# A change to a kernel

A Trainium2 kernel in raw Bass. Each change is traced through the code before it is run; then its result is given, and at the end why.

## The inputs

The reference program's inputs, by name, type and shape:

~~~text
L0_attn_a_x: float32 [4, 512, 128]
L0_attn_a_Wk: float32 [64, 128]
L0_attn_a_Wv: float32 [64, 128]
L0_attn_a_Wq: float32 [64, 128]
L0_attn_a_fast_alpha: float32 []
L0_attn_a_slow_alpha: float32 []
L0_attn_a_nm_w1: float32 [128, 64]
L0_attn_a_nm_b1: float32 [128]
L0_attn_a_nm_w2: float32 [64, 128]
L0_attn_a_nm_b2: float32 [64]
L0_attn_a_ir_w1: float32 [64, 128]
L0_attn_a_ir_b1: float32 [64]
L0_attn_a_ir_w2: float32 [1, 64]
L0_attn_a_ir_b2: float32 [1]
L0_attn_a_pw: float32 [3, 128]
L0_attn_a_Wo: float32 [128, 64]
L0_attn_a_norm_w: float32 [64]
L0_attn_b_wq: float32 [128, 1024]
L0_attn_b_wk: float32 [128, 1024]
L0_attn_b_wv: float32 [128, 1024]
L0_attn_b_wo: float32 [1024, 128]
L0_attn_b_proj: float32 [64, 64]
L0_attn_b_w1: float32 [128, 512]
L0_attn_b_b1: float32 [512]
L0_attn_b_w2: float32 [512, 128]
L0_attn_b_b2: float32 [128]
L0_attn_b_g1: float32 [128]
L0_attn_b_beta1: float32 [128]
L0_attn_b_g2: float32 [128]
L0_attn_b_beta2: float32 [128]
L0_ffn_w_gate: float32 [352, 128]
L0_ffn_w_up: float32 [352, 128]
L0_ffn_w_down: float32 [128, 352]
~~~

## The kernel

This version passes the check below. Parts that the changes do not touch are left out, as marked.

~~~python
import math
from contextlib import ExitStack
import numpy as np
import concourse.bass as bass
from concourse import mybir
F32 = mybir.dt.float32
I32 = mybir.dt.int32
ALU = mybir.AluOpType
ACT = mybir.ActivationFunctionType
AX = mybir.AxisListType.X
B, S, D = 4, 512, 128
P = 128
NT = S // P
NQ = 2
TT = NQ * NT
HB = P // 2
DS = 64
NF = 352
NBLK = 16
NH, DH = 16, 64
NP = NH // 2
DV = DH + 1
# ... lines 23 to 28 stand in the diff
SURPRISE = math.log(0.7 / 0.3)
# ... lines 30 to 39 left out
def spread(x, axis, n):
    dims = [list(d) for d in x.ap]
    return bass.AP(tensor=x.tensor, offset=x.offset, ap=dims[:axis] + [[0, n]] + dims[axis:])
# ... lines 43 to 49 left out
def build_program(nc, x_in, pack, gate_up, alphas, out):
    ctx = ExitStack()
    with ctx:
        def sb(name, shape):
            return ctx.enter_context(nc.sbuf_tensor(name, shape, F32))
# ... lines 55 to 58 left out
        for key, cols in PACKS.items():
            rows = DS if key == "m" else P
            packed[key] = sb(f"w_{key}", [rows, sum(n for _, n in cols)])
            at = 0
# ... lines 63 to 75 left out
        decay_d = sb("decay_d", [P, 2, P])
# ... lines 77 to 81 left out
        X = sb("X", [P, TT, D])
        XB = sb("XB", [P, TT, D])
        Y = sb("Y", [P, TT, D])
        YT = sb("YT", [P, TT * P])
        big = sb("big", [P, TT, D])
        big2 = sb("big2", [P, TT, D])
        bst = sb("bst", [P, TT, 6])
# ... lines 89 to 95 stand in the diff
        rn = sb("rn", [P, 2 * TT])
        gn = sb("gn", [P, TT * P])
# ... lines 98 to 105 left out
        R = sb("R", [P, TT, 2, P])
        LAT = sb("LAT", [P, TT, 4, P])
        LXc = sb("LXc", [P, TT, 2, P])
        LTb = sb("LTb", [P, TT, 2, P])
        LBD = sb("LBD", [P, TT, 2, P])
# ... lines 111 to 119 left out
        u2 = sb("u2", [P, TT])
# ... lines 121 to 123 left out
        drow = sb("drow", [1, TT * P])
# ... lines 125 to 147 stand in the diff
        KN = flatT[:, 0:2 * S].rearrange("p (a k) -> p a k", a=2)
# ... lines 149 to 155 stand in the diff
        ATT = gn[:, 0:S]
        PS = ctx.enter_context(nc.psum_tensor("PS", [P, 8, 512], F32))
        def bank(k):
            return PS[:, k, :]
# ... lines 160 to 162 left out
        s_setd, s_setp, s_seta, s_setc = sem("s_setd"), sem("s_setp"), sem("s_seta"), sem("s_setc")
# ... lines 164 to 177 stand in the diff
        assert last - first == len(names) - 1
# ... lines 179 to 181 left out
        def end_turn(eng, name):
            eng.sem_inc(done, 1)
# ... lines 184 to 190 stand in the diff
        @block.sync
        def _(sp):
            for j in range(2):
                sp.dma_start(pows[:, j, P + 1:P + 2], alphas[j].to_broadcast([P, 1]), allow_slow_non_contiguous=True).then_inc(s_al, 16)
# ... lines 195 to 215 left out
            with sp.Fori(0, B // NQ) as i:
# ... lines 217 to 219 left out
                to = turns(out)[bass.ds(i, 1)].rearrange("a b (c p) d -> p (a b c) d", p=P)
# ... lines 221 to 227 left out
        def quantise(eng, step, src, dst, rows):
            n = src.shape[-1]
            nb = n // NBLK
            blocks = src.rearrange("p (b k) -> p b k", k=NBLK)
            a, b_, m = qa[0:rows, 0:n], qb_[0:rows, 0:n], qm[0:rows, 0:n]
            mx, sc, rc = (qs[k][0:rows, 0:nb] for k in ("max", "sc", "rc"))
            step(eng.tensor_reduce(mx, blocks, AX, ALU.max, apply_absolute_value=True))
            step(eng.tensor_scalar(sc, mx, 1.0 / 6.0, 1e-12, ALU.mult, ALU.max))
            step(eng.reciprocal(rc, sc))
            step(eng.tensor_tensor(a.rearrange("p (b k) -> p b k", k=NBLK), blocks, spread(rc, 2, NBLK), ALU.mult))
            step(eng.tensor_scalar(m.bitcast(I32), a.bitcast(I32), 0x7F800000, None, ALU.bitwise_and))
            step(eng.tensor_scalar(m, m, 1.0, 1.5 * 2 ** 22, ALU.max, ALU.mult))
            step(eng.scalar_tensor_tensor(b_, a, 1.0 - 2.0 ** -24, m, ALU.mult, ALU.add))
# ... lines 241 to 252 stand in the diff
            for k in range(1, 7):
# ... lines 254 to 274 left out
            v.tensor_tensor(decay_d[:], decay_t[:, 0:4:2, :], spread(w["diag"], 1, 2), ALU.mult).then_inc(s_setd, 1)
            v.wait_ge(s_setp, 3)
            v.tensor_copy(wq_p, PS[:, 4:6, :].rearrange("p a n -> p (a n)")).then_inc(s_qkw, 1)
# ... lines 278 to 306 stand in the diff
                step(v.tensor_reduce(ss[:], big[:].rearrange("p c (s k) -> p (c s) k", s=2), AX, ALU.add))
                v.tensor_scalar(ss[:], ss[:], 1e-24, None, ALU.max).then_inc(e["kq_ss"], 1)
                pw = kqv[:, :, 3 * DS:3 * DS + 3]
                step(v.tensor_reduce(pmax[:], pw, AX, ALU.max))
                v.tensor_tensor(pexp[:], pw, spread(pmax[:], 2, 3), ALU.subtract).then_inc(e["pw_ready"], 1)
                v.wait_ge(e["kq_rn"], 1)
                step(v.tensor_tensor(kqk[:, :, 0:2, :], kq, spread(rn[:].rearrange("p (c s) -> p c s", s=2), 3, DS), ALU.mult))
                for q in range(NQ):
                    v.wait_ge(e["nu_psum"], q + 1)
                    bk = bank(2 + 2 * q)
                    v.tensor_scalar(seq(ug, q), bk[:, NT * DS:NT * DS + NT], w["irb2"], 0.0, ALU.add, ALU.is_gt)
                    step(v.tensor_tensor(seq(nu, q), bk[:, 0:NT * DS].rearrange("p (c k) -> p c k", k=DS), spread(w["nmb2"], 1, NT), ALU.add))
                v.tensor_tensor(kqk[:, :, 2, :], kqk[:, :, 0, :], spread(ug[:], 2, DS), ALU.mult).then_inc(e["gates_ready"], 1)
                for n in range(TT):
# ... lines 321 to 333 stand in the diff
                        pr = bank(n)[:, 0:2 * P].rearrange("p (m k) -> p m k", m=2)
                        if k:
# ... lines 336 to 342 stand in the diff
                                                      w["diag"][:, h * HB:(h + 1) * HB].unsqueeze(1).to_broadcast([P, 2, HB]), ALU.mult)
                        ins.then_inc(e["lv_dve"], 1)
                for n in range(TT):
                    v.wait_ge(e["lv_dve"], (LEVELS - 1) * TT + n + 1)
# ... lines 347 to 388 left out
                step(v.tensor_reduce(u2[:], t64[:], AX, ALU.add))
                v.tensor_scalar(u2[:], u2[:], 1.0 / (1.0 + 1e-6), SURPRISE, ALU.mult, ALU.is_gt).then_inc(e["u2_ready"], 1)
# ... lines 391 to 396 stand in the diff
                v.tensor_tensor(b4, pf[:], spread(coef[:, :, 0:2], 3, DS), ALU.mult)
                step(v.tensor_tensor(b5, W[:], spread(coef[:, :, 2:4], 3, DS), ALU.mult))
# ... lines 399 to 406 left out
                step(v.tensor_reduce(st["var"][:], u64[:], AX, ALU.add))
                v.tensor_scalar(st["var"][:], st["var"][:], 1.0 / DS, 1e-6, ALU.mult, ALU.add).then_inc(e["rms_var"], 1)
                v.wait_ge(e["rms_rstd"], 1)
                v.tensor_tensor(o[:], o[:], spread(st["rstd"][:], 2, DS), ALU.mult).then_inc(e["on_ready"], 1)
                for q in range(NQ):
                    v.wait_ge(e["oa_psum"], q + 1)
# ... lines 413 to 450 stand in the diff
                        v.scalar_tensor_tensor(to[:, p % 2], bk, 0.0, ex, ALU.max, ALU.add).then_inc(e[n + "_ready"], 1)
# ... lines 452 to 457 stand in the diff
                        v.wait_ge(e["sc_psum"], 2 * p + h + 1)
                        sc = bank(5 + h).rearrange("p (c k) -> p c k", k=P)
# ... lines 460 to 473 stand in the diff
                        v.wait_ge(e["o_psum"], 2 * p + h + 1)
                        oh = bank(5 + h)[:, 0:4 * DV].rearrange("p (c k) -> p c k", c=4)
                        if p or h:
                            v.wait_ge(e["at_ready"], 2 * p + h)
                        step(v.tensor_scalar(den[:, h], oh[:, :, DH], 1e-6, None, ALU.add))
                        step(v.reciprocal(rden[:, h], den[:, h]))
                        if p >= 2:
# ... lines 481 to 491 stand in the diff
                    v.wait_ge(e["m2_psum"], q + 1)
                    v.tensor_tensor(seq(X, q), seq(X, q), bank(q).rearrange("p (c k) -> p c k", k=D), ALU.add).then_inc(e["x3_ready"], 1)
# ... lines 494 to 496 left out
        @block.gpsimd
# ... lines 498 to 504 stand in the diff
                def rstd(n):
# ... lines 506 to 545 stand in the diff
            a.wait_ge(s_setp, 1)
# ... lines 547 to 556 left out
            with a.Fori(0, B // NQ) as _i:
                step = Chain(a, e["act_step"])
                def yT(n, q):
                    a.wait_ge(e["yT_psum"], (n - 1) * NQ + q + 1)
                    a.copy(YT[:, q * S:(q + 1) * S], bank(q)).then_inc(e["yT_ready"], 1)
# ... lines 562 to 605 left out
                for c in range(1, NT):
                    for q in range(NQ):
                        a.wait_ge(e["nrow_psum"], (c - 1) * NQ + q + 1)
                        a.copy(nrow[:, q * NT + c, :], bank(1 + q)[0:1, c * DS:(c + 1) * DS]).then_inc(e["nrow_ready"], 1)
                for q in range(NQ):
                    a.wait_ge(e["onT_psum"], q + 1)
                    a.copy(onT[:, q * S:(q + 1) * S], bank(q)[0:DS, :]).then_inc(e["onT_ready"], 1)
# ... lines 613 to 642 stand in the diff
                    a.copy(VV[:, p % 2, :, :, 0:DH].rearrange("p c m k -> p (c m) k"),
                           bank(3).rearrange("p (c k) -> p c k", k=DH)).then_inc(e["v_ready"], 1)
                from_projection(0)
                for p in range(NS + 1):
# ... lines 647 to 653 left out
                    if p:
                        a.wait_ge(e["atT_psum"], p)
# ... lines 656 to 661 stand in the diff
                    for j in range(NJ):
# ... lines 663 to 668 left out
        def _(t):
# ... lines 670 to 685 left out
            for j, name in enumerate(("wqT", "wkT")):
                for p in range(NP):
                    ins = t.matmul(bank(4 + 2 * j + p // 4)[:, (p % 4) * P:(p % 4 + 1) * P], w[name][:, p * P:(p + 1) * P], w["projbd"],
# ... lines 689 to 712 stand in the diff
                                       start=True, stop=True)
                    ins.then_inc(e["kqv_psum"], 1)
# ... lines 715 to 718 left out
                for q in range(NQ):
                    t.wait_ge(e["gelu_ready"], q + 1)
                    t.wait_ge(e["kqv_ready"], q + 1)
                    bk = bank(2 + 2 * q)
# ... lines 723 to 732 left out
                for n in range(TT):
                    t.wait_ge(e["kT_ready"], n + 1)
                    flat = kT[:, n].rearrange("p m k -> p (m k)")
                    t.matmul(bank(n)[:, 0:2 * P], kT[:, n, 0, :], flat[:, 0:2 * P], start=True, stop=True)
                    t.matmul(bank(n)[:, 2 * P:4 * P], kT[:, n, 2, :], flat[:, P:3 * P], start=True, stop=True).then_inc(e["kk_psum"], 1)
                def transposed_power(k, n):
                    t.wait_ge(e["lv_dve"], k * TT + n + 1)
                    for m in range(2):
                        ins = t.transpose(bank(n)[:, (2 + m) * P:(3 + m) * P], LBD[:, n, m, :], ident)
                    ins.then_inc(e["lT_psum"], 1)
# ... lines 743 to 749 stand in the diff
                        lo, hi = (HB if k == LEVELS - 1 else 0), (HB if k == 0 else P)
                        for m in range(2):
                            ins = t.matmul(bank(n)[:, m * P + lo:m * P + hi], LTb[:, n, m, :], LXc[:, n, m, lo:hi], start=True, stop=True)
                        ins.then_inc(e["lv_psum"], 1)
# ... lines 754 to 785 left out
                for c in range(NT):
# ... lines 787 to 803 left out
                    for q in range(NQ):
                        n = q * NT + c
                        for m in range(2):
                            to = bank(2 + q)[:, c * P + m * DS:c * P + (m + 1) * DS]
# ... lines 808 to 818 stand in the diff
                    for q in range(NQ):
# ... lines 820 to 824 left out
                        if c < NT - 1:
                            to = bank(1 + q)[0:1, (c + 1) * DS:(c + 2) * DS]
# ... lines 827 to 830 left out
                        to = bank(3 + 4 * q)[:, c * DS:(c + 1) * DS]
# ... lines 832 to 841 left out
                for q in range(NQ):
                    t.wait_ge(e["onT_ready"], q + 1)
                    for c in range(NT):
                        n = q * NT + c
# ... lines 846 to 872 stand in the diff
                            wd = min(P, NF - k * P)
                            ins = t.matmul(bank(7 * (1 - c // NT))[:, (c % NT) * P:(c % NT + 1) * P], hqT[0:wd, c % 2, k * P:(k + 1) * P],
                                           w_dn[0:wd, k, :], start=(k == 0), stop=(k == 2))
# ... lines 876 to 885 stand in the diff
                        t.wait_ge(e["v_ready"], p)
                    t.matmul(bank(2), wk_p[:, cols], YT[:, q * S:(q + 1) * S], start=True, stop=True).then_inc(e["k_psum"], 1)
                    t.matmul(bank(1), wq_p[:, cols], YT[:, q * S:(q + 1) * S], start=True, stop=True).then_inc(e["q_psum"], 1)
# ... lines 889 to 891 left out
                def out_project(p):
# ... lines 893 to 899 left out
                    ins.then_inc(e["wo_done"], 1)
# ... lines 901 to 906 stand in the diff
                project(0)
                for p in range(NS):
                    s = p % 2
                    t.wait_ge(e["k_ready"], p + 1)
                    if p >= 2:
                        t.wait_ge(e["atT_ready"], p - 1)
                    for c in range(NT):
                        ins = t.transpose(bank(4)[:, c * P:(c + 1) * P], KTp[:, s, c * P:(c + 1) * P], ident)
                    ins.then_inc(e["kn_psum"], 1)
                    t.wait_ge(e["q_ready"], p + 1)
                    if p:
                        t.wait_ge(e["at_ready"], 2 * p)
                    for c in range(NT):
                        for h in range(2):
# ... lines 921 to 923 left out
                            if c == NT - 1:
                                ins.then_inc(e["sc_psum"], 1)
# ... lines 926 to 932 stand in the diff
                    ins.then_inc(e["kv_psum"], 1)
                    if p < NS - 1:
                        project(p + 1)
# ... lines 936 to 942 stand in the diff
                            t.matmul(to, QT[:, s, c * P:(c + 1) * P], KVs[:, s, c - 1], start=True, stop=False, skip_group_check=True)
# ... lines 944 to 946 left out
                        if c % 2:
# ... lines 948 to 956 stand in the diff
                        i = q * NJ + j
                        if i >= 6:
# ... lines 959 to 964 stand in the diff
# ... lines 965 to 973 left out
def kernel(**inputs):
# ... lines 975 to 983 left out
    bd = np.zeros((P, 2 * DV), np.float32)
# ... lines 985 to 1011 left out
~~~

## The check

Each version is built for the chip and then run in the instruction-level simulator with its race detector on. The run must end, and the outputs must be finite and agree with the reference within bounds. A version can fail by a data race, a semaphore race, a deadlock, NaN or inf, wrong values, a read of memory that it has not written, or a refusal by the build. The simulator fills memory that was never written with NaN and refuses most reads of bytes that still belong to an earlier tile. The race detector takes semaphore waits and drains, with what follows from them, as order. Queue order serves between TensorE's matmuls and transposes, except in the row-tile case below; on another engine it does not order a compute instruction's write after an earlier compute instruction's read, whatever the distance. It also counts as data races, when nothing orders them, two engines on one PSUM bank and 32-partition quadrant, reads included; two matmuls from different row tiles of one tiling mode into one bank and quadrant; and two Pool instructions in which different Q7 cores both read or both write the same 16 partitions, the cores being counted from each operand's start partition. A wait on an engine's compute instruction covers its earlier compute instructions. Most reads of SBUF or PSUM bytes last written under another tensor's name are refused, padding included.

## Change 1, to the kernel above

~~~diff
--- before.py
+++ after.py
@@ -23,6 +23,7 @@
 FF = 512
 NJ = FF // P
 LEVELS = 6
+YSTEP = 4
 LAG = 3
 GATE = 0.1
 LN_DECAY = math.log(1.0 - GATE)
@@ -89,7 +90,6 @@
         mv = sb("mv", [P, TT, 2])
         st = {n: sb(f"st_{n}", [P, TT]) for n in ("var", "rstd")}
         mhalf = sb("mhalf", [P, 2 * TT])
-        ones = sb("ones", [P, P])
         kqv = sb("kqv", [P, TT, 3 * DS + 3])
         kqk = sb("kqk", [P, TT, 3, DS])
         ss = sb("ss", [P, 2 * TT])
@@ -125,23 +125,28 @@
         nrow = sb("nrow", [1, TT, DS])
         gT = kT[:].rearrange("p n m k -> p (n m k)")[:, 0:TT * 2 * P].rearrange("p (n m k) -> p n m k", m=2, k=P)
         onT = gi[:]
-        u2r = gn[:].rearrange("p (n k) -> p n k", k=P)
         mdec = LBD[:].rearrange("p n m k -> p (n m k)")[:, 0:TT * P].rearrange("p (n k) -> p n k", k=P)
         flatX = LXc[:].rearrange("p n m k -> p (n m k)")
         flatT = LTb[:].rearrange("p n m k -> p (n m k)")
         gu_nat = flatX[0:88, 0:8 * P].rearrange("p (g k) -> p g k", k=P)
         gu_q = flatT[0:88, 0:8 * P].rearrange("p (g k) -> p g k", k=P)
         wdn_q = flatT[:, 8 * P:8 * P + NF]
-        sg = sb("sg", [P, 2, NF])
-        hh = sb("hh", [P, 2, NF])
-        hq = sb("hq", [P, 2, NF])
+        flatL = LAT[:].rearrange("p n m k -> p (n m k)")
+        flatR = R[:].rearrange("p n m k -> p (n m k)")
+        sg = flatL[:, 0:4 * NF].rearrange("p (a k) -> p a k", a=4)
+        su = flatL[:, 4 * NF:8 * NF].rearrange("p (a k) -> p a k", a=4)
+        hh = flatR[:, 0:4 * NF].rearrange("p (a k) -> p a k", a=2)
+        hq = flatT[:, 0:4 * NF].rearrange("p (a k) -> p a k", a=2)
+        hn = flatX[:, 0:4 * NF].rearrange("p (a k) -> p a k", a=2)
+        hr = kqk[:].rearrange("p n m k -> p (n m k)")[:, 0:4 * NF].rearrange("p (a k) -> p a k", a=2)
         hqT = sb("hqT", [P, 2, 3 * P])
+        hs = {n: sb(f"hs_{n}", [P, 4, 2 * NF // NBLK]) for n in ("max", "sc", "rc")}
         qa = big[:].rearrange("p n k -> p (n k)")
         qb_ = big2[:].rearrange("p n k -> p (n k)")
         qm = LBD[:].rearrange("p n m k -> p (n m k)")[:, 0:TT * P]
         qs = {n: sb(f"qs_{n}", [P, 64]) for n in ("max", "sc", "rc")}
         rq, rk, eq, ek = (flatX[:, j * S:(j + 1) * S] for j in range(4))
-        flatA = LAT[:].rearrange("p n m k -> p (n m k)")
+        flatA = flatL
         QT = flatA[:, 0:2 * S].rearrange("p (a k) -> p a k", a=2)
         KTp = flatA[:, 2 * S:4 * S].rearrange("p (a k) -> p a k", a=2)
         G = flatA.rearrange("p (q j k) -> p q j k", q=NQ, j=NJ)
@@ -149,7 +154,6 @@
         AT = flatT[:, 2 * S:4 * S].rearrange("p (a c m k) -> p a c m k", a=2, c=NT, m=2)
         SC = R[:].rearrange("p (a c) m k -> p a c m k", a=2)
         VV = sb("VV", [P, 2, NT, 2, DV])
-        KVd = gn[:, S:S + 6 * DV].rearrange("p (c k) -> p c k", c=3)
         KVs = big[:].rearrange("p n k -> p (n k)")[:, 0:12 * DV].rearrange("p (a c k) -> p a c k", a=2, c=3)
         den = sb("den", [P, 2, 4])
         rden = sb("rden", [P, 2, 4])
@@ -164,14 +168,14 @@
         s_setq, s_ones, s_mhalf, s_qkw = sem("s_setq"), sem("s_ones"), sem("s_mhalf"), sem("s_qkw")
         names = """x_in x_out dve_step act_step pool_step
             ln_var ln_rstd y_ready yT_psum yT_ready
-            kqv_psum kqv_ready nm_psum ir_psum gelu_ready nu_psum kq_ss kq_rn pw_ready pexp_ready gates_ready k_ready_n
-            kT_psum kT_ready qTs_ready kk_psum lat_ready r0_ready lv_psum lv_dve lc_ready lT_psum lT_ready
+            kqv_psum kqv_ready nm_psum ir_psum gelu_ready nu_psum kq_ss kq_rn pw_ready pexp_ready gates_ready
+            kT_psum kT_ready qTs_ready kk_psum lat_ready lt0_ready r0_ready lv_psum lv_dve lc_ready lT_psum lT_ready
             bd_ready xT_psum xT_ready r1_psum r1_ready z_psum z_ready zx_psum r_ready gT_psum gT_ready
-            w_psum w_ready s_psum s_ready p_psum pf_ready u2_ready u2r_ready ct_psum mexp_ready mdec_ready
+            w_psum w_ready s_psum s_ready p_psum pf_ready u2_ready ct_psum mexp_ready mdec_ready
             nus_ready nrow_psum nrow_ready ns_psum rms_var rms_rstd on_ready onT_psum onT_ready oa_psum
-            x1_ready gu_psum silu_ready gu_used hq_ready hqT_psum hqT_ready hqT_used x_ready
+            x1_ready gu_psum gu_ready h_ready rc_ready hn_ready hr_ready hq_ready hqT_psum hqT_ready hqT_used x_ready
             q_psum k_psum v_psum qmin_ready kmin_ready qexp_ready kexp_ready q_ready k_ready v_ready kn_psum kn_ready
-            sc_psum sc_ready kv_psum kv_ready o_psum at_ready atT_psum atT_ready wo_done att_ready
+            sc_psum sc_ready kv_psum kvm_ready kv_ready o_psum at_ready atT_psum atT_ready wo_done att_ready
             m1_psum g_ready m2_psum x3_ready""".split()
         e = {n: sem(n) for n in names}
         first, last = e[names[0]].num, e[names[-1]].num
@@ -184,7 +188,6 @@
             eng.wait_ge(go[name], 1)
             eng.sem_clear(go[name])
         ident, tri = w["ident"], w["tri"]
-        LNS = 6
         NS = NQ * NP
         def seq(x, q):
             return x[:, q * NT:(q + 1) * NT]
@@ -241,12 +244,14 @@
             step(eng.tensor_tensor(a, b_, m, ALU.subtract))
             return eng.tensor_tensor(dst.rearrange("p (b k) -> p b k", k=NBLK), a.rearrange("p (b k) -> p b k", k=NBLK),
                                      spread(sc, 2, NBLK), ALU.mult)
+        def in_blocks(x):
+            return x.rearrange("p (b k) -> p b k", k=NBLK)
+        NG = TT // 2
         @block.vector
         def _(v):
             chain0 = Chain(v, s_setc)
             chain0(v.memset(pows[:, :, 0:P], 0.0))
             chain0(v.memset(pows[:, :, P:P + 1], 1.0))
-            v.memset(ones[:], 1.0).then_inc(s_ones, 1)
             v.memset(VV[:, :, :, :, DH:DV], 1.0).then_inc(s_ones, 1)
             v.wait_ge(s_al, 32)
             chain0(v.tensor_tensor(a2k[:, :, 0:1], pows[:, :, P + 1:P + 2], pows[:, :, P + 1:P + 2], ALU.mult))
@@ -278,29 +283,31 @@
             v.tensor_copy(wk_p, PS[:, 6:8, :].rearrange("p a n -> p (a n)")).then_inc(s_qkw, 1)
             v.wait_ge(s_setd, 4)
             v.wait_ge(s_seta, 2)
-            v.wait_ge(s_ones, 2)
+            v.wait_ge(s_ones, 1)
             with v.Fori(0, B // NQ) as _i:
                 step = Chain(v, e["dve_step"])
                 count = dict.fromkeys(("ln", "x"), 0)
-                def layernorm(src, dst, gain=None, shift=None):
-                    for n in range(TT):
+                def layernorm(q, src, dst, gain=None, shift=None):
+                    chunks = range(q * NT, (q + 1) * NT)
+                    for n in chunks:
                         ins = v.bn_stats(bst[:, n, :], src[:, n, :])
                     step(ins)
-                    for n in range(TT):
+                    for n in chunks:
                         ins = v.bn_aggr(mv[:, n, :], bst[:, n, :])
                     step(ins)
-                    v.tensor_scalar(st["var"][:], mv[:, :, 1], 1e-5, None, ALU.add).then_inc(e["ln_var"], 1)
+                    v.tensor_scalar(seq(st["var"], q), seq(mv, q)[:, :, 1], 1e-5, None, ALU.add).then_inc(e["ln_var"], 1)
                     count["ln"] += 1
                     v.wait_ge(e["ln_rstd"], count["ln"])
-                    for n in range(TT):
+                    for n in chunks:
                         ins = v.tensor_scalar(dst[:, n, :], src[:, n, :], mv[:, n, 0:1], st["rstd"][:, n:n + 1], ALU.subtract, ALU.mult)
                     if gain is not None:
                         step(ins)
-                        step(v.tensor_tensor(dst[:], dst[:], spread(gain, 1, TT), ALU.mult))
-                        ins = v.tensor_tensor(dst[:], dst[:], spread(shift, 1, TT), ALU.add)
+                        step(v.tensor_tensor(seq(dst, q), seq(dst, q), spread(gain, 1, NT), ALU.mult))
+                        ins = v.tensor_tensor(seq(dst, q), seq(dst, q), spread(shift, 1, NT), ALU.add)
                     return ins
                 v.wait_ge(e["x_in"], 16)
-                layernorm(X, Y).then_inc(e["y_ready"], 1)
+                for q in range(NQ):
+                    layernorm(q, X, Y).then_inc(e["y_ready"], 1)
                 v.wait_ge(e["kqv_ready"], NQ)
                 kq = kqv[:, :, 0:2 * DS].rearrange("p c (s k) -> p c s k", s=2)
                 step(v.tensor_tensor(big[:], kqv[:, :, 0:2 * DS], kqv[:, :, 0:2 * DS], ALU.mult))
@@ -321,13 +328,11 @@
                     v.wait_ge(e["kk_psum"], n + 1)
                     kk = bank(n).rearrange("p (m k) -> p m k", m=4)
                     v.tensor_tensor(LAT[:, n], kk, decay_t[:], ALU.mult)
-                    v.tensor_tensor(LTb[:, n], kk[:, 0:4:3, :], decay_d[:], ALU.mult)
                     for r in range(2):
                         rows = slice(r * HB, (r + 1) * HB)
                         ins = v.tensor_tensor(LXc[rows, n, :, 0:HB], bank(n)[rows, :].rearrange("p (m k) -> p m k", m=4)[:, 0:4:3, r * HB:(r + 1) * HB],
                                               decay_c[rows], ALU.mult)
-                    step(ins)
-                    v.tensor_tensor(LXc[:, n, :, HB:P], spread(w["eyec"], 1, 2), LXc[:, n, :, 0:HB], ALU.subtract).then_inc(e["lat_ready"], 1)
+                    ins.then_inc(e["lat_ready"], 1)
                 for k in range(LEVELS):
                     for n in range(TT):
                         v.wait_ge(e["lv_psum"], k * TT + n + 1)
@@ -336,7 +341,7 @@
                             v.wait_ge(e["lv_dve"], (k - 1) * TT + n + 1)
                             ins = v.tensor_tensor(LXc[:, n, :, HB:P], LXc[:, n, :, HB:P], pr[:, :, HB:P], ALU.add)
                         else:
-                            v.wait_ge(e["lat_ready"], n + 1)
+                            v.wait_ge(e["lt0_ready"], n + 1)
                         if k < LEVELS - 1:
                             for h in range(2):
                                 ins = v.tensor_tensor(LBD[:, n, :, h * HB:(h + 1) * HB], pr[:, :, 0:HB],
@@ -391,6 +396,9 @@
                 v.wait_ge(e["u2_ready"], 1)
                 step(v.tensor_scalar(u2g[:], u2[:], GATE, None, ALU.mult))
                 v.tensor_tensor(nus[:], nu[:], spread(u2g[:], 2, DS), ALU.mult).then_inc(e["nus_ready"], 1)
+                for q in range(NQ):
+                    v.wait_ge(e["mexp_ready"], q + 1)
+                    v.tensor_tensor(seq(mdec, q), seq(mdec, q), spread(tri, 1, NT), ALU.mult).then_inc(e["mdec_ready"], 1)
                 b4 = big[:].rearrange("p c (m k) -> p c m k", m=2)
                 b5 = big2[:].rearrange("p c (m k) -> p c m k", m=2)
                 v.wait_ge(e["w_ready"], TT)
@@ -413,38 +421,47 @@
                     v.tensor_tensor(seq(X, q), seq(X, q), bank(5 + q).rearrange("p (c k) -> p c k", k=D), ALU.add).then_inc(e["x1_ready"], 1)
                 v.wait_ge(e["x1_ready"], NQ)
                 def ffn(turn):
-                    step(layernorm(X, Y))
-                    flat = Y[:].rearrange("p c k -> p (c k)")
-                    quantise(v, step, flat, flat, P).then_inc(e["y_ready"], 1)
-                    v.wait_ge(e["y_ready"], (2, 5)[turn])
-                    for c in range(TT):
-                        n = turn * TT + c
-                        v.wait_ge(e["silu_ready"], n + 1)
-                        v.wait_ge(e["gu_psum"], n + 1)
-                        v.tensor_tensor(hh[:, c % 2], sg[:, c % 2], bank(3 + 2 * (c % 2))[:, 0:NF], ALU.mult).then_inc(e["gu_used"], 1)
-                        v.wait_ge(e["gu_used"], n + 1)
+                    for q in range(NQ):
+                        step(layernorm(q, X, Y))
+                        flat = seq(Y, q).rearrange("p c k -> p (c k)")
+                        quantise(v, step, flat, flat, P).then_inc(e["y_ready"], 1)
+                        v.wait_ge(e["y_ready"], ((1, 4)[turn]) * NQ + q + 1)
+                    def scales(g):
+                        n, r = turn * NG + g, (turn * NG + g) % 4
+                        v.wait_ge(e["h_ready"], n + 1)
+                        if n >= 4:
+                            v.wait_ge(e["hq_ready"], n - 3)
+                        step(v.tensor_reduce(hs["max"][:, r], in_blocks(hh[:, n % 2]), AX, ALU.max, apply_absolute_value=True))
+                        step(v.tensor_scalar(hs["sc"][:, r], hs["max"][:, r], 1.0 / 6.0, 1e-12, ALU.mult, ALU.max))
+                        v.reciprocal(hs["rc"][:, r], hs["sc"][:, r]).then_inc(e["rc_ready"], 1)
+                    def to_grid(g):
+                        n = turn * NG + g
+                        a, m, b_ = hn[:, n % 2], qm[:, 0:2 * NF], qb_[:, 0:2 * NF]
+                        v.wait_ge(e["hn_ready"], n + 1)
+                        step(v.tensor_scalar(m.bitcast(I32), a.bitcast(I32), 0x7F800000, None, ALU.bitwise_and))
+                        step(v.tensor_scalar(m, m, 1.0, 1.5 * 2 ** 22, ALU.max, ALU.mult))
+                        step(v.scalar_tensor_tensor(b_, a, 1.0 - 2.0 ** -24, m, ALU.mult, ALU.add))
                         if n >= 2:
-                            v.wait_ge(e["hqT_psum"], n - 1)
-                        quantise(v, step, hh[:, c % 2], hq[:, c % 2], P).then_inc(e["hq_ready"], 1)
-                        v.wait_ge(e["hq_ready"], n + 1)
-                        if c == NT + 1:
-                            down_sum(turn, 0)
-                    down_sum(turn, 1)
+                            v.wait_ge(e["hq_ready"], n - 1)
+                        v.tensor_tensor(hr[:, n % 2], b_, m, ALU.subtract).then_inc(e["hr_ready"], 1)
+                        v.wait_ge(e["hr_ready"], n + 1)
+                    scales(0)
+                    for g in range(NG):
+                        if g + 1 < NG:
+                            scales(g + 1)
+                        to_grid(g)
+                    for q in range(NQ):
+                        down_sum(turn, q)
                     v.wait_ge(e["x_ready"], (turn + 1) * NQ)
                 def down_sum(turn, q):
                     v.wait_ge(e["hqT_used"], turn * TT + (q + 1) * NT)
                     v.tensor_tensor(seq(X, q), seq(X, q), bank(7 * (1 - q)).rearrange("p (c k) -> p c k", k=D), ALU.add).then_inc(e["x_ready"], 1)
                 ffn(0)
-                step(layernorm(X, XB))
-                layernorm(XB, Y, w["g1"], w["be1"]).then_inc(e["y_ready"], 1)
+                def attention_input(q):
+                    step(layernorm(q, X, XB))
+                    layernorm(q, XB, Y, w["g1"], w["be1"]).then_inc(e["y_ready"], 1)
                 def phi(p):
-                    sides = ((bank(2), rk, ek, KTp, "k"), (bank(1), rq, eq, QT, "q"))
-                    for bk, low, ex, to, n in sides:
-                        v.wait_ge(e[n + "_psum"], p + 1)
-                        if p:
-                            v.wait_ge(e[n + "exp_ready"], p)
-                        v.tensor_scalar(low, bk, 0.0, None, ALU.min).then_inc(e[n + "min_ready"], 1)
-                    for bk, low, ex, to, n in sides:
+                    for bk, ex, to, n in ((bank(2), ek, KTp, "k"), (bank(1), eq, QT, "q")):
                         v.wait_ge(e[n + "exp_ready"], p + 1)
                         if p >= 2:
                             v.wait_ge(e["o_psum"], 2 * (p - 1))
@@ -452,6 +469,10 @@
                 def attended(q):
                     v.wait_ge(e["wo_done"], (q + 1) * NP)
                     v.tensor_tensor(seq(XB, q), seq(XB, q), bank(7).rearrange("p (c k) -> p c k", k=D), ALU.add).then_inc(e["att_ready"], 1)
+                def mlp_input(q):
+                    v.wait_ge(e["att_ready"], q + 1)
+                    layernorm(q, XB, Y, w["g2"], w["be2"]).then_inc(e["y_ready"], 1)
+                attention_input(0)
                 phi(0)
                 for p in range(NS):
                     for h in range(2):
@@ -460,14 +481,9 @@
                         v.tensor_tensor(SC[:, p % 2, :, h, :], sc, spread(tri, 1, NT), ALU.mult).then_inc(e["sc_ready"], 1)
                     v.wait_ge(e["kv_psum"], p + 1)
                     kv = bank(0)[:, 0:3 * 2 * DV].rearrange("p (c k) -> p c k", c=3)
-                    if p:
-                        v.wait_ge(e["kv_ready"], p)
-                    step(v.tensor_tensor(KVd, kv, spread(w["bd"], 1, 3), ALU.mult))
                     if p >= 2:
                         v.wait_ge(e["o_psum"], 2 * (p - 1))
-                    v.tensor_copy(KVs[:, p % 2, 0], KVd[:, 0])
-                    step(v.tensor_tensor(KVs[:, p % 2, 1], KVd[:, 0], KVd[:, 1], ALU.add))
-                    v.tensor_tensor(KVs[:, p % 2, 2], KVs[:, p % 2, 1], KVd[:, 2], ALU.add).then_inc(e["kv_ready"], 1)
+                    v.tensor_tensor(KVs[:, p % 2], kv, spread(w["bd"], 1, 3), ALU.mult).then_inc(e["kvm_ready"], 1)
                     if p < NS - 1:
                         phi(p + 1)
                     for h in range(2):
@@ -481,11 +497,14 @@
                             v.wait_ge(e["atT_psum"], p - 1)
                         v.tensor_tensor(AT[:, p % 2, 2 * h:2 * h + 2].rearrange("p c m k -> p (c m) k"), oh[:, :, 0:DH],
                                         spread(rden[:, h], 2, DH), ALU.mult).then_inc(e["at_ready"], 1)
+                    if p == 1:
+                        attention_input(1)
                     if p == NP:
                         attended(0)
+                    if p == NP + 2:
+                        mlp_input(0)
                 attended(NQ - 1)
-                v.wait_ge(e["att_ready"], NQ)
-                layernorm(XB, Y, w["g2"], w["be2"]).then_inc(e["y_ready"], 1)
+                mlp_input(NQ - 1)
                 step(v.tensor_tensor(XB[:], XB[:], spread(w["mb2"], 1, TT), ALU.add))
                 step(v.tensor_tensor(X[:], XB[:], X[:], ALU.add))
                 for q in range(NQ):
@@ -498,7 +517,7 @@
         def _(g):
             g.memset(mhalf[:], -0.5).then_inc(s_mhalf, 1)
             g.wait_ge(s_mhalf, 1)
-            g.wait_ge(s_ones, 2)
+            g.wait_ge(s_ones, 1)
             g.wait_ge(s_dec, 16 * 8)
             g.wait_ge(s_pack["a"], 16)
             with g.Fori(0, B // NQ) as _i:
@@ -506,40 +525,91 @@
                     g.wait_ge(e["ln_var"], n)
                     if n > 1:
                         g.wait_ge(e["ln_rstd"], n - 1)
-                    g.tensor_tensor(st["rstd"][:], st["var"][:], mhalf[:, 0:TT], ALU.pow).then_inc(e["ln_rstd"], 1)
+                    q = (n - 1) % NQ if n not in (5, 6, 7, 8) else (n - 5) // 2
+                    g.tensor_tensor(seq(st["rstd"], q), seq(st["var"], q), mhalf[:, 0:NT], ALU.pow).then_inc(e["ln_rstd"], 1)
                 rstd(1)
+                rstd(2)
                 g.wait_ge(e["kq_ss"], 1)
                 g.tensor_tensor(rn[:], ss[:], mhalf[:], ALU.pow).then_inc(e["kq_rn"], 1)
                 g.memset(St[:, :, 0, :, :], 0.0)
-                g.wait_ge(e["gates_ready"], 1)
+                for n in range(TT):
+                    g.wait_ge(e["lat_ready"], n + 1)
+                    g.tensor_tensor(LTb[:, n], LAT[:, n, 0:4:3, :], spread(w["diag"], 1, 2), ALU.mult)
+                    g.tensor_tensor(LXc[:, n, :, HB:P], spread(w["eyec"], 1, 2), LXc[:, n, :, 0:HB], ALU.subtract).then_inc(e["lt0_ready"], 1)
+                def compact(k):
+                    for n in range(TT):
+                        g.wait_ge(e["lv_dve"], k * TT + n + 1)
+                        g.tensor_tensor(LXc[:, n, :, 0:HB], LBD[:, n, :, 0:HB], LBD[:, n, :, HB:P], ALU.add).then_inc(e["lc_ready"], 1)
                 vals = kqv[:, :, 2 * DS:3 * DS]
+                compact(0)
                 g.tensor_copy(R[:, :, 0, 0:DS], vals)
+                compact(1)
                 g.tensor_tensor(R[:, :, 1, 0:DS], vals, spread(ug[:], 2, DS), ALU.mult)
                 for m in range(2):
+                    compact(2 + m)
                     keys = kqk[:, :, 2 * m, :]
                     ins = g.tensor_tensor(R[:, :, m, DS:P], keys, acol[:, m:m + 1].unsqueeze(1).to_broadcast([P, TT, DS]), ALU.mult)
                 ins.then_inc(e["r0_ready"], 1)
-                for k in range(LEVELS - 1):
-                    for n in range(TT):
-                        g.wait_ge(e["lv_dve"], k * TT + n + 1)
-                        g.tensor_tensor(LXc[:, n, :, 0:HB], LBD[:, n, :, 0:HB], LBD[:, n, :, HB:P], ALU.add).then_inc(e["lc_ready"], 1)
+                compact(4)
+                assert LEVELS == 6
                 for m in range(2):
                     ins = g.tensor_tensor(kd[:, m], kqk[:, :, 2 * m, :], kdcol[:, m:m + 1].unsqueeze(1).to_broadcast([P, TT, DS]), ALU.mult)
                 g.wait_ge(e["kT_ready"], TT)
                 for m in range(2):
                     ins = g.tensor_tensor(qTs[:, :, m, :], kT[:, :, 1, :], spread(arow[:, m, :], 1, TT), ALU.mult)
                 ins.then_inc(e["qTs_ready"], 1)
-                g.wait_ge(e["u2_ready"], 1)
-                g.tensor_tensor(u2r, spread(ones[:], 1, TT), spread(u2[:], 2, P), ALU.mult).then_inc(e["u2r_ready"], 1)
-                for q in range(NQ):
-                    g.wait_ge(e["mexp_ready"], q + 1)
-                    g.tensor_tensor(seq(mdec, q), seq(mdec, q), spread(tri, 1, NT), ALU.mult).then_inc(e["mdec_ready"], 1)
                 g.wait_ge(e["rms_var"], 1)
-                g.wait_ge(e["ln_rstd"], 1)
                 g.tensor_tensor(st["rstd"][:], st["var"][:], mhalf[:, 0:TT], ALU.pow).then_inc(e["rms_rstd"], 1)
                 g.wait_ge(e["rms_rstd"], 1)
-                for n in range(2, LNS + 1):
+                def ffn(turn):
+                    def product(i):
+                        n = turn * NG + i
+                        g.wait_ge(e["gu_ready"], 2 * n + 2)
+                        if n >= 2:
+                            g.wait_ge(e["hn_ready"], n - 1)
+                        at = (2 * n) % 4
+                        g.tensor_tensor(hh[:, n % 2], sg[:, at:at + 2].rearrange("p a k -> p (a k)"),
+                                        su[:, at:at + 2].rearrange("p a k -> p (a k)"), ALU.mult).then_inc(e["h_ready"], 1)
+                    def scaled(i):
+                        n = turn * NG + i
+                        g.wait_ge(e["rc_ready"], n + 1)
+                        g.wait_ge(e["h_ready"], n + 1)
+                        if n >= 2:
+                            g.wait_ge(e["hr_ready"], n - 1)
+                        g.tensor_tensor(in_blocks(hn[:, n % 2]), in_blocks(hh[:, n % 2]), spread(hs["rc"][:, n % 4], 2, NBLK),
+                                        ALU.mult).then_inc(e["hn_ready"], 1)
+                    def rescaled(i):
+                        n = turn * NG + i
+                        g.wait_ge(e["hr_ready"], n + 1)
+                        if n >= 2:
+                            g.wait_ge(e["hqT_psum"], 2 * (n - 1))
+                        g.tensor_tensor(in_blocks(hq[:, n % 2]), in_blocks(hr[:, n % 2]), spread(hs["sc"][:, n % 4], 2, NBLK),
+                                        ALU.mult).then_inc(e["hq_ready"], 1)
+                    product(0)
+                    product(1)
+                    for i in range(NG):
+                        scaled(i)
+                        if i + 2 < NG:
+                            product(i + 2)
+                        rescaled(i)
+                rstd(3)
+                rstd(4)
+                ffn(0)
+                rstd(5)
+                rstd(6)
+                for p in range(NS):
+                    g.wait_ge(e["kvm_ready"], p + 1)
+                    g.tensor_tensor(KVs[:, p % 2, 1], KVs[:, p % 2, 0], KVs[:, p % 2, 1], ALU.add).then_inc(e["kv_ready"], 1)
+                    g.wait_ge(e["kv_ready"], 2 * p + 1)
+                    g.tensor_tensor(KVs[:, p % 2, 2], KVs[:, p % 2, 1], KVs[:, p % 2, 2], ALU.add).then_inc(e["kv_ready"], 1)
+                    if p == 1:
+                        rstd(7)
+                        rstd(8)
+                    if p == NP + 2:
+                        rstd(9)
+                for n in range(10, 13):
                     rstd(n)
+                ffn(1)
                 end_turn(g, "gpsimd")
         @block.scalar
         def _(a):
@@ -613,30 +683,43 @@
                 def ffn(turn, n_y):
                     for q in range(NQ):
                         yT(n_y, q)
+                        if q == 0:
+                            gate_up(turn, 0)
+                            gate_up(turn, 1)
+                            gate_up(turn, 2)
+                            gate_up(turn, 3)
                     def out_of_psum(m):
                         a.wait_ge(e["hqT_psum"], m + 1)
                         if m >= 2:
                             a.wait_ge(e["hqT_used"], m - 1)
-                        a.copy(hqT[:, m % 2, 0:2 * P], bank(6)[:, 0:2 * P])
-                        a.copy(hqT[0:NF - 2 * P, m % 2, 2 * P:3 * P], bank(6)[0:NF - 2 * P, 2 * P:3 * P]).then_inc(e["hqT_ready"], 1)
+                        bk = bank((6, 1)[m % 2])
+                        a.copy(hqT[:, m % 2, 0:2 * P], bk[:, 0:2 * P])
+                        a.copy(hqT[0:NF - 2 * P, m % 2, 2 * P:3 * P], bk[0:NF - 2 * P, 2 * P:3 * P]).then_inc(e["hqT_ready"], 1)
                     for c in range(TT):
-                        n = turn * TT + c
-                        a.wait_ge(e["gu_psum"], n + 1)
-                        if n >= 2:
-                            a.wait_ge(e["gu_used"], n - 1)
-                        a.activation(sg[:, c % 2], bank(2 + 2 * (c % 2))[:, 0:NF], ACT.Silu).then_inc(e["silu_ready"], 1)
-                        if c >= 1:
-                            out_of_psum(n - 1)
-                    out_of_psum(turn * TT + TT - 1)
+                        if c % 2 == 0 and c + 4 < TT:
+                            gate_up(turn, c + 4)
+                            gate_up(turn, c + 5)
+                        out_of_psum(turn * TT + c)
+                def gate_up(turn, c):
+                    n = turn * TT + c
+                    a.wait_ge(e["gu_psum"], n + 1)
+                    if n >= 4:
+                        a.wait_ge(e["h_ready"], n // 2 - 1)
+                    a.activation(sg[:, n % 4], bank(2 + 2 * (c % 2))[:, 0:NF], ACT.Silu)
+                    a.copy(su[:, n % 4], bank(3 + 2 * (c % 2))[:, 0:NF]).then_inc(e["gu_ready"], 1)
                 ffn(0, 2)
-                for q in range(NQ):
-                    yT(3, q)
+                yT(3, 0)
                 def from_projection(p):
+                    for n, bk, low in (("k", bank(2), rk), ("q", bank(1), rq)):
+                        a.wait_ge(e[n + "_psum"], p + 1)
+                        if p:
+                            a.wait_ge(e[n + "exp_ready"], p)
+                        a.activation(low, bk, ACT.Relu, scale=-1.0).then_inc(e[n + "min_ready"], 1)
                     for n, low, ex in (("k", rk, ek), ("q", rq, eq)):
                         a.wait_ge(e[n + "min_ready"], p + 1)
                         if p:
                             a.wait_ge(e[n + "_ready"], p)
-                        a.activation(ex, low, ACT.Exp).then_inc(e[n + "exp_ready"], 1)
+                        a.activation(ex, low, ACT.Exp, scale=-1.0).then_inc(e[n + "exp_ready"], 1)
                     a.wait_ge(e["v_psum"], p + 1)
                     if p >= 2:
                         a.wait_ge(e["o_psum"], 2 * (p - 1))
@@ -656,6 +739,9 @@
                         if p > 1:
                             a.wait_ge(e["wo_done"], p - 1)
                         a.copy(ATT, bank(4)).then_inc(e["atT_ready"], 1)
+                    if p == YSTEP:
+                        a.wait_ge(e["yT_psum"], 2 * NQ + 2)
+                        a.copy(YT[:, S:2 * S], bank(4)).then_inc(e["yT_ready"], 1)
                 for q in range(NQ):
                     yT(4, q)
                 for q in range(NQ):
@@ -689,24 +775,25 @@
                                    start=True, stop=True)
             ins.then_inc(s_setp, 1)
             t.wait_ge(s_seta, 2)
-            t.wait_ge(s_ones, 2)
+            t.wait_ge(s_ones, 1)
             t.wait_ge(s_qkw, 2)
             t.wait_ge(s_setd, 4)
             with t.Fori(0, B // NQ) as _i:
                 def tile(n):
                     return YT[:, n * P:(n + 1) * P]
-                def turn_y(k):
-                    t.wait_ge(e["y_ready"], k)
+                def turn_y(k, q, to=None):
+                    t.wait_ge(e["y_ready"], (k - 1) * NQ + q + 1)
                     if k > 1:
-                        t.wait_ge(e["yT_ready"], (k - 1) * NQ)
-                    for q in range(NQ):
-                        for c in range(NT):
-                            ins = t.transpose(bank(q)[:, c * P:(c + 1) * P], Y[:, q * NT + c, :], ident)
-                        ins.then_inc(e["yT_psum"], 1)
+                        t.wait_ge(e["yT_ready"], (k - 1) * NQ + q)
+                    for c in range(NT):
+                        ins = t.transpose((bank(q) if to is None else to)[:, c * P:(c + 1) * P], Y[:, q * NT + c, :], ident)
+                    ins.then_inc(e["yT_psum"], 1)
                 def turned(k, q):
                     t.wait_ge(e["yT_ready"], (k - 1) * NQ + q + 1)
-                turn_y(1)
-                for q in range(NQ):
+                turn_y(1, 0)
+                for q in range(NQ):
+                    if q + 1 < NQ:
+                        turn_y(1, q + 1)
                     turned(1, q)
                     for c in range(NT):
                         ins = t.matmul(bank(2 + 2 * q + c // 2)[:, (c % 2) * 256:(c % 2) * 256 + 3 * DS + 3], tile(q * NT + c), w["wkqvp"],
@@ -743,7 +830,7 @@
                 for k in range(LEVELS):
                     for n in range(TT):
                         if k == 0:
-                            t.wait_ge(e["lat_ready"], n + 1)
+                            t.wait_ge(e["lt0_ready"], n + 1)
                         else:
                             t.wait_ge(e["lT_ready"], (k - 1) * TT + n + 1)
                             t.wait_ge(e["lc_ready"], (k - 1) * TT + n + 1)
@@ -808,11 +895,11 @@
                             t.matmul(to, LAT[:, n, 1 + m, :], W[:, n, m, :], start=True, stop=False)
                             ins = t.matmul(to, qTs[:, n, m, :], St[:, q, c, m, :], start=False, stop=True)
                         ins.then_inc(e["p_psum"], 1)
-                t.wait_ge(e["u2r_ready"], 1)
+                t.wait_ge(e["u2_ready"], 1)
                 t.matmul(bank(1)[:, 0:TT], tri, u2[:], start=True, stop=True).then_inc(e["ct_psum"], 1)
                 for q in range(NQ):
                     for c in range(NT):
-                        ins = t.matmul(bank(4 * q)[:, c * P:(c + 1) * P], u2r[:, q * NT + c, :], tri, start=True, stop=True)
+                        ins = t.matmul(bank(4 * q)[:, c * P:(c + 1) * P], u2[:, q * NT + c:q * NT + c + 1].to_broadcast([P, P]), tri, start=True, stop=True)
                     ins.then_inc(e["ct_psum"], 1)
                 t.wait_ge(e["nus_ready"], 1)
                 for c in range(NT):
@@ -846,27 +933,32 @@
                         ins = t.matmul(bank(5 + q)[:, c * P:(c + 1) * P], onT[:, n * P:(n + 1) * P], wo_n[:], start=True, stop=True)
                     ins.then_inc(e["oa_psum"], 1)
                 def ffn(turn, k_y):
-                    turn_y(k_y)
                     def gate_up_of(c):
                         n = turn * TT + c
                         if c % NT == 0:
+                            if c == 0:
+                                turn_y(k_y, 0)
                             turned(k_y, c // NT)
                         if n >= 2:
-                            t.wait_ge(e["gu_used"], n - 1)
+                            t.wait_ge(e["gu_ready"], n - 1)
                         for j in range(2):
                             ins = t.matmul(bank(2 + 2 * (c % 2) + j)[:, 0:NF], tile(c), w_gu[:, j * NF:(j + 1) * NF], start=True, stop=True)
                         ins.then_inc(e["gu_psum"], 1)
-                    gate_up_of(0)
+                    for c in range(NT):
+                        gate_up_of(c)
+                    turn_y(k_y, 1)
                     for c in range(TT):
                         n = turn * TT + c
-                        if c < TT - 1:
-                            gate_up_of(c + 1)
-                        t.wait_ge(e["hq_ready"], n + 1)
-                        if n:
-                            t.wait_ge(e["hqT_ready"], n)
+                        if c % 2 == 0 and c + 4 < TT:
+                            gate_up_of(c + 4)
+                            gate_up_of(c + 5)
+                        t.wait_ge(e["hq_ready"], n // 2 + 1)
+                        if n >= 2:
+                            t.wait_ge(e["hqT_ready"], n - 1)
                         for k in range(3):
                             wd = min(P, NF - k * P)
-                            ins = t.transpose(bank(6)[0:wd, k * P:(k + 1) * P], hq[:, c % 2, k * P:k * P + wd], ident)
+                            ins = t.transpose(bank((6, 1)[n % 2])[0:wd, k * P:(k + 1) * P],
+                                              hq[:, (n // 2) % 2, (n % 2) * NF + k * P:(n % 2) * NF + k * P + wd], ident)
                         ins.then_inc(e["hqT_psum"], 1)
                         t.wait_ge(e["hqT_ready"], n + 1)
                         for k in range(3):
@@ -876,10 +968,12 @@
                         ins.then_inc(e["hqT_used"], 1)
                 t.wait_ge(e["x1_ready"], NQ)
                 ffn(0, 2)
-                turn_y(3)
-                turned(3, NQ - 1)
+                turn_y(3, 0)
+                turned(3, 0)
                 def project(p):
                     q, cols = p // NP, slice((p % NP) * P, (p % NP + 1) * P)
+                    if p == NP:
+                        turned(3, 1)
                     if p:
                         t.wait_ge(e["q_ready"], p)
                         t.wait_ge(e["k_ready"], p)
@@ -901,6 +995,8 @@
                 def turn_attention(p):
                     t.wait_ge(e["at_ready"], 2 * p + 2)
                     t.wait_ge(e["kn_ready"], min(p + 2, NS))
+                    if p >= YSTEP:
+                        turned(3, 1)
                     for c in range(NT):
                         ins = t.transpose(bank(4)[:, c * P:(c + 1) * P], AT[:, p % 2, c].rearrange("p m k -> p (m k)"), ident)
                     ins.then_inc(e["atT_psum"], 1)
@@ -926,7 +1022,7 @@
                     t.wait_ge(e["kn_ready"], p + 1)
                     t.wait_ge(e["v_ready"], p + 1)
                     if p:
-                        t.wait_ge(e["kv_ready"], p)
+                        t.wait_ge(e["kvm_ready"], p)
                     for c in range(NT - 1):
                         ins = t.matmul(bank(0)[:, c * 2 * DV:(c + 1) * 2 * DV], KN[:, s, c * P:(c + 1) * P],
                                        VV[:, s, c].rearrange("p m k -> p (m k)"), start=True, stop=True)
@@ -936,7 +1032,7 @@
                     if p:
                         turn_attention(p - 1)
                     t.wait_ge(e["sc_ready"], 2 * p + 2)
-                    t.wait_ge(e["kv_ready"], p + 1)
+                    t.wait_ge(e["kv_ready"], 2 * p + 2)
                     for c in range(NT):
                         to = bank(5 + c // 2)[:, (c % 2) * 2 * DV:(c % 2 + 1) * 2 * DV]
                         if c:
@@ -948,9 +1044,12 @@
                             ins.then_inc(e["o_psum"], 1)
                     if p:
                         out_project(p - 1)
+                    if p == YSTEP:
+                        t.wait_ge(e["atT_ready"], p)
+                        turn_y(3, 1, bank(4))
                 turn_attention(NS - 1)
                 out_project(NS - 1)
-                turn_y(4)
+                turn_y(4, 0)
                 for q in range(NQ):
                     turned(4, q)
                     for j in range(NJ):
@@ -959,6 +1058,8 @@
                             t.wait_ge(e["g_ready"], i - 5)
                         t.matmul(bank(2 + i % 6), w["w1"][:, j * P:(j + 1) * P], YT[:, q * S:(q + 1) * S], start=True, stop=True)\
                             .then_inc(e["m1_psum"], 1)
+                    if q + 1 < NQ:
+                        turn_y(4, q + 1)
                 for q in range(NQ):
                     t.wait_ge(e["g_ready"], (q + 1) * NJ)
                     for c in range(NT):
~~~

### Trace

1. The diff in order.
- Constants: `YSTEP` is added. `ones`, `u2r` and `KVd` go. `sg`, `su`, `hh`, `hq`, `hn` and `hr` become views of LAT, R, LTb, LXc and kqk, and `hs` is new.
- Semaphores: `lt0_ready`, `gu_ready`, `h_ready`, `rc_ready`, `hn_ready`, `hr_ready` and `kvm_ready` come; `k_ready_n`, `u2r_ready`, `silu_ready` and `gu_used` go.
- Vector: layernorm per sequence, no LTb write, mdec moved in, FFN split into `scales` and `to_grid`, a shorter `phi`, KVs masked in place, `attention_input(1)` at p=1, `mlp_input(0)` at p=NP+2.
- Pool: new rstd indexing, LTb/LXc writes, `compact`, an FFN part and the KV sums.
- ACT: `gate_up` into sg/su, hqT out of banks 6 and 1, Relu/Exp with scale -1, and a copy of bank 4 into YT at p=YSTEP.
- TensorE: per-sequence `turn_y`, u2 broadcast as stationary operand, FFN reorder, bank 4 reused for `turn_y(3, 1, bank(4))`.

2. View sizes. 8*NF = 2816 fits LAT's 4096. 4*NF = 1408 fits R (2048), LTb (2048), LXc (2048) and kqk (8*3*64 = 1536). All keep the owning tensor's name. Removed names have no printed reader left.

3. Does the rstd half match the layernorm half? Vector's order is k=1: q0, q1; FFN: q0, q1; attention_input(0): q0 twice; attention_input(1): q1 twice; mlp: q0, q1; FFN: q0, q1. Pool gives n=1..4 -> 0,1,0,1; n=5,6 -> 0; n=7,8 -> 1; n=9,10 -> 0,1; n=11,12 -> 0,1. They match. Pool runs 7 and 8 at p==1 and 9 at p==NP+2=10, as Vector does. The dropped `ln_rstd` wait before the RMS pow is covered: Vector waited for ln_rstd 2 before it raised rms_var.

4. y_ready counts: `(1, 4)[turn] * NQ + q + 1` gives 3, 4 and 9, 10. TensorE's `(k - 1) * NQ + q + 1` gives 3, 4 for k=2, 5, 6 for k=3, 7, 8 for k=4 and 9, 10 for k=5. Consistent.

5. LTb now comes from `LAT[:, n, 0:4:3, :]` times diag on Pool. Pool waits for lat_ready n+1, whose Vector instruction follows the LAT write, and that wait covers earlier ones. The diag and eyec packs are ordered through ln_var, raised after Vector's setup. The old form used `decay_t[:, 0:4:2]` and the new one implies matrices 0 and 3. Whether matrices 2 and 3 agree inside the diagonal blocks stands in omitted lines, so this stays open.

6. Can the FFN deadlock? ACT: yT q0, gate_up 0..3 (gu_ready 4), yT q1. TensorE: gate_up_of 0..3, where c=2 waits for gu_ready 1, then turn_y q1. Pool: product 0 (gu_ready 2), product 1 (4), scaled 0 (rc_ready 1), product 2 (gu_ready 6), rescaled 0. Vector: scales 0, scales 1, to_grid 0, scales 2 (h_ready 3). ACT's gate_up 4 needs h_ready 1. Last trip: g=3, hq_ready 4 lets TensorE do c=6, 7. Nothing circles. Ring reuse: sg slot n%4 waits for h_ready n//2-1, which covers pair n//2-2; hs slot n%4 waits for hq_ready n-3. Both are right.

7. Banks in the FFN: bank 1 holds yT q1 and then hqT for odd n. The first odd transpose, n=1, follows `turned(k_y, 1)` in gate_up_of(4), so the ACT copy is done. Later ones wait for hqT_ready n-1, which covers n-2. Bank 0 takes the down sums from c=4, long after yT q0. Closed.

8. KV sums: Vector writes KVs[p%2] and raises kvm_ready p+1. TensorE rewrites bank 0 after kvm_ready p. Pool adds with kv_ready 2p+1 between, and TensorE waits for 2p+2. Slot reuse waits for o_psum 2*(p-1). Closed. NP = 16//2 = 8 and NS = 16, so `project(8)`, issued in trip 7, needs yT_ready 6. That comes at p=4, so there is no cycle.

9. Bank 4 around YSTEP=4. End of TensorE's trip 4: `t.wait_ge(e["atT_ready"], p)` (4), then `turn_y(3, 1, bank(4))` writes bank 4 and raises yT_psum to 6. ACT, in its trip 4 after the ATT copy that makes atT_ready 4, waits for yT_psum 6, runs `a.copy(YT[:, S:2 * S], bank(4))` and raises yT_ready to 6. Which TensorE write to bank 4 comes next? Trip 5 has `t.wait_ge(e["k_ready"], p + 1)` (6), `t.wait_ge(e["atT_ready"], p - 1)` (4), then transposes KTp into bank 4. The guard `if p >= YSTEP: turned(3, 1)` sits in `turn_attention(4)`, which runs only after the kn transposes, scores, kv and project(6) of trip 5.

10. Does one of those waits cover the ACT copy anyway? atT_ready 4 is raised by the instruction before that copy, so no. k_ready 6 comes from Vector's `phi(5)` in its trip 4, which waits for kexp_ready 6 and o_psum 8. o_psum 8 dates from TensorE's trip 3. kexp_ready 6 is from ACT's `from_projection(5)`. Its call stands in the omitted lines 647-653. `from_projection(0)` precedes the loop and the omitted part comes before the ATT copy, which suggests the `p + 1` form, in trip 4 ahead of the YT copy. Were it called as trip 5's own, k_ready 6 would cover the copy; the loop's shape speaks for the first.

11. Taking the first form, TensorE may write bank 4 for kn(5) while ACT reads bank 4 for YT, on all quadrants. The Trainium skill's PSUM page says that a TensorE write and a ScalarE read in one bank and quadrant at once raise PSUM_COLLISION, and the check counts it as a data race. YT would also take K columns in place of Y. Queue order on TensorE does not hold back ACT's read. The count is fixed, so no schedule adds the missing edge.

12. Remaining places. The u2 broadcast is a step-0 stationary read of u2, ordered by u2_ready. Relu(-x), then Exp(-r), gives exp(min(x,0)). rk and ek reuse waits for kexp_ready p and k_ready p. mdec on Vector waits for mexp_ready. These close.

13. Weighing: the unordered pair on bank 4, ACT's YT copy against the kn transposes of trip 5, is the strongest finding and arises in the first outer iteration. The decay matrix question would give wrong values, but the printed lines do not settle it. The forecast is a data race on PSUM bank 4.

Verdict before the run: it fails with a data race (chance of passing: 15 in 100).

### Result

The version failed with a data race.

~~~text
PsumBankConflict: PSUM bank conflict (core 0): Activation READ(PS) and the earlier PE WRITE(PS) both use PSUM bank 4, partitions 0-31, and nothing orders them: the earlier instruction is PE instruction #753 and engine Activation is only synchronized with PE instructions through #749.
Prior Instruction I-3649 :  PE Matmult out=[dt.float32@PS_set+2432:[[4096, 128], [1, 128]]] in=[dt.float32@w_a_set:[[645, 128], [1, 128]], dt.float32@LAT_set+1920:[[4096, 128], [1, 128]]] start_tensor_calc=True stop_tensor_calc=True is_transpose=True tile_size=(128, 128) tile_position=(0, 0)  update:S[kn_psum]++1
Current Instruction I-2235 : ACT TensorCopy wait:S[yT_psum]>=6 out=[dt.float32@YT_set+512:[[1024, 128], [1, 512]]] in=[dt.float32@PS_set+2048:[[4096, 128], [1, 512]]]  update:S[yT_ready]++1
~~~

## Trying a fix

Steps 9 to 11 found this fault. `LAT_set+1920` to `PS_set+2432` with `kn_psum` is trip 5's last KTp transpose, PE #753; ACT's `yT_psum>=6` copy knows PE only through #749. A repair must hold those transposes until `yT_ready` 6, before the first bank-4 write.

~~~diff
--- before.py
+++ after.py
@@ -1005,4 +1005,6 @@
                     s = p % 2
                     t.wait_ge(e["k_ready"], p + 1)
+                    if p > YSTEP:
+                        turned(3, 1)
                     if p >= 2:
                         t.wait_ge(e["atT_ready"], p - 1)
~~~

From trip 5 on, `turned(3, 1)` waits for `yT_ready` 6, which ACT's copy itself raises, so its read of bank 4 precedes all four transposes. ACT reaches that copy on `atT_psum` 4 and `yT_psum` 6, both from TensorE's trip 4, and `y_ready` 6 comes from Vector's p=1, so no cycle appears. The later bank-4 writes follow in queue order. The remaining risk is a second fault that this one hid, such as the open decay matrix question. Chance of passing: 85 in 100.

The patched version passed the check.

The run confirms that the edge before trip 5's K transposes is enough and that no second fault was hidden, within the check's bounds; the patched version was not run on a chip. The try's argument that ACT reaches its copy passed over what ACT does in the left-out lines 647-653; that the run ended shows that nothing there closes a cycle. The patch cures the fault and gives up no part of the change, only the possible overlap of those transposes with ACT's copy. From trip 6 on the new wait is already met, as are the later `turned(3, 1)` waits in `turn_attention` and `project`.

## Why change 1 failed

The deciding rule, in the check and the Trainium skill's PSUM page, is that two engines need order on one bank and quadrant. Before the change `turn_y(3)` used banks 0 and 1 and `turned(3, NQ - 1)` followed ahead of the loop, so the `atT_ready` wait had only the ATT copy to cover. By that page a chip can be harmed as well: where the two accesses overlap in time, it raises PSUM_COLLISION and the read can return wrong data. The failing version was not run on a chip.

The trace in hindsight. The forecast was right. Step 9 decided it by asking which TensorE write to bank 4 follows the YT copy and finding the guard only in `turn_attention(4)`.

Steps 9 and 11 hold. Step 10 rested on omitted lines: it placed `from_projection(5)` in ACT's trip 4 ahead of the YT copy. The reported conflict confirms that `k_ready` 6 does not cover that copy.

Step 5 left open whether decay matrices 2 and 3 agree inside the diagonal blocks. The patched version keeps that `LAT[:, n, 0:4:3, :]` line, so it does no harm within the check's bounds.

To carry over. When a PSUM bank is lent to an extra transpose inside a pipelined loop, find the very next write to that bank in the writer's issue order and check that a wait before it covers the extra reader. A wait on the reader's preceding copy, or one placed before a later write, does not.
